# A change to a kernel

A Trainium2 kernel in Tile for eight cores. Each change is traced through the code before it is run; then its result is given, and at the end why.

## The inputs

From the reference program:

~~~python
kernel_name = 'mk_seq_preln_d1_jaxref_r8_f16ede'
~~~

The reference program's inputs, by name, type and shape, before any split over the cores:

~~~text
L0_attn_x: bfloat16 [8, 256, 256]
L0_attn_Wq: bfloat16 [256, 256]
L0_attn_bq: bfloat16 [256]
L0_attn_Wk: bfloat16 [256, 256]
L0_attn_bk: bfloat16 [256]
L0_attn_Wv: bfloat16 [256, 256]
L0_attn_bv: bfloat16 [256]
L0_attn_Wo: bfloat16 [256, 256]
L0_attn_bo: bfloat16 [256]
L0_ffn_router_w: bfloat16 [256, 8]
L0_ffn_w1: bfloat16 [8, 256, 1024]
L0_ffn_w2: bfloat16 [8, 512, 256]
L0_ffn_w_gate: bfloat16 [256, 1024]
L0_ffn_w_up: bfloat16 [256, 1024]
L0_ffn_w_down: bfloat16 [1024, 256]
~~~

## The kernel

This version passes the check below.

~~~python
import concourse.bass as bass
import concourse.tile as tile
from concourse import mybir
from concourse.dve_ops import TENSOR_MUL_SAT
from concourse.kernels.custom_comms.operand import get_peer_info
from concourse.libnrt import ArmIdentity
from concourse.masks import make_identity
AF = mybir.ActivationFunctionType
ALU = mybir.AluOpType
ET = mybir.EngineType
BF = mybir.dt.bfloat16
F16 = mybir.dt.float16
F32 = mybir.dt.float32
I32 = mybir.dt.int32
U32 = mybir.dt.uint32
GROUPS = [list(range(8))]
BIG = 3.0e38
def input_shard_spec():
    return {"L0_attn_x": (("core_a", "core_b", "hbm"), None, None)}
def kernel(tc: tile.TileContext, ins: dict, outs: list) -> None:
    nc = tc.nc
    out = outs[0]
    by_logical = {a.logical: a.pa for a in (ArmIdentity(k, n=128) for k in range(128))}
    x_d = ins["L0_attn_x"]
    with tc.sbuf_pool(name="w", bufs=1) as wp, tc.sbuf_pool(name="a", bufs=1) as ap, tc.sbuf_pool(
        name="t", bufs=3
    ) as tp, tc.psum_pool(name="ps", bufs=1) as ps, tc.manual_schedule(
        engines={ET.PE, ET.Activation, ET.DVE, ET.SP, ET.Pool}
    ):
        xt = ap.tile([128, 2, 256], BF, name="xt")
        wraw = {n: wp.tile([128, 2, 256], BF, name=f"wr_{n}") for n in "kvqo"}
        ball = ap.tile([128, 4, 256], BF, name="ball")
        nc.vector.memset(ball[:].bitcast(F32), 0.0)
        brow = {n: ball[:, i, :] for i, n in enumerate("kqvo")}
        wr = ap.tile([128, 2, 8], BF, name="wr")
        def load_w(n):
            nc.sync.dma_start(out=wraw[n][:], in_=ins[f"L0_attn_W{n}"][:, :].rearrange("(j p) d -> p j d", p=128))
        def load_b(n, eng):
            eng.dma_start(out=brow[n][0:1], in_=ins[f"L0_attn_b{n}"][:].unsqueeze(0))
        def load_k(name, src, nk):
            t = wp.tile([128, nk, src.shape[-1]], BF, name=name)
            nc.sync.dma_start(out=t[:], in_=src.rearrange("(k p) e -> p k e", p=128))
            return t
        nc.sync.dma_start(out=xt[:], in_=x_d[0].rearrange("(j p) d -> p j d", p=128))
        load_w("k")
        load_w("v")
        load_w("q")
        wg = load_k("wg", ins["L0_ffn_w_gate"][:, :], 2)
        load_b("q", nc.sync)
        load_w("o")
        load_b("o", nc.sync)
        nc.sync.dma_start(out=wr[:], in_=ins["L0_ffn_router_w"][:, :].rearrange("(k p) e -> p k e", p=128))
        wu = load_k("wu", ins["L0_ffn_w_up"][:, :], 2)
        w1, w2, wd = [], [], []
        for e in range(8):
            if e == 7:
                wd.append(load_k("wd0", ins["L0_ffn_w_down"][0:512, :], 4))
            w1.append(load_k(f"w1_{e}", ins["L0_ffn_w1"][e], 2))
            w2.append(load_k(f"w2_{e}", ins["L0_ffn_w2"][e], 4))
        wd.append(load_k("wd1", ins["L0_ffn_w_down"][512:1024, :], 4))
        zb = ap.tile([128, 512], BF, name="zb")
        nc.vector.memset(zb[:].bitcast(F32), 0.0)
        onesb = ap.tile([128, 256], BF, name="onesb")
        nc.vector.memset(onesb[:], 1.0)
        m1 = ap.tile([128, 1], F32, name="m1")
        nc.vector.memset(m1[:], -1.0)
        eps = ap.tile([128, 1], F32, name="eps")
        nc.vector.memset(eps[:], 1e-5)
        nc.scalar.preload_act_table_set("natural_log_exp_and_others")
        nc.vector.memset(ball[32:33, 0:2, :], 1.0)
        for n in "kv":
            load_b(n, nc.gpsimd)
        ident = ap.tile([128, 128], BF, name="ident")
        make_identity(nc, ident[:])
        uinc = ap.tile([128, 256], BF, name="uinc")
        nc.gpsimd.affine_select(uinc[:], onesb[:], pattern=[[1, 256]], compare_op=ALU.is_ge, fill=0.0, base=0, channel_multiplier=-1)
        ustr = ap.tile([128, 128], BF, name="ustr")
        nc.gpsimd.affine_select(ustr[:], onesb[:, 0:128], pattern=[[1, 128]], compare_op=ALU.is_gt, fill=0.0, base=0, channel_multiplier=-1)
        pair = [(0, 2), (1, 3), (6, 7)]
        def bank(where, shape=(128, 2, 256), dt=F32):
            return ps.tile(list(shape), dt, name=f"b{where}")
        def clear(t, n=1):
            for _ in range(n):
                nc.tensor.matmul(t[:].rearrange("p a b -> p (a b)"), lhsT=zb[:, 0:128], rhs=zb[:], start=True, stop=True)
        y5 = bank(5)
        clear(y5, 4)
        wT = {}
        wps = {}
        def transpose_w(n, where):
            wps[n] = bank(where, dt=BF)
            for et in range(2):
                for k in range(2):
                    nc.tensor.transpose(wps[n][:, k, et * 128:(et + 1) * 128], wraw[n][:, et, k * 128:(k + 1) * 128], ident[:])
            wT[n] = wp.tile([128, 2, 256], BF, name=f"wT_{n}")
        def stats(src, tag):
            st = tp.tile([128, 6], F32, name=f"st{tag}")
            nc.vector.bn_stats(st[:], src)
            mv = tp.tile([128, 2], F32, name=f"mv{tag}")
            nc.vector.bn_aggr(mv[:], st[:])
            rs = tp.tile([128, 1], F32, name=f"rs{tag}")
            ln = tp.tile([128, 1], F32, name=f"ln{tag}")
            nc.scalar.activation(ln[:], mv[:, 1:2], AF.Ln, bias=eps[:])
            nc.scalar.activation(rs[:], ln[:], AF.Exp, scale=-0.5)
            return mv, rs
        def norm(dst, src, mv, rs):
            nc.vector.tensor_scalar(dst, src, mv[:, 0:1], rs[:], ALU.subtract, ALU.mult)
        def tok(j):
            return slice(j * 128, (j + 1) * 128)
        def transpose_tok(src, j, where):
            p_ = bank(where, (128, 2, 128), BF)
            for k in range(2):
                nc.tensor.transpose(p_[:, k, :], src[:, j, k * 128:(k + 1) * 128], ident[:])
            return p_
        xn = ap.tile([128, 2, 256], BF, name="xn")
        xnT = ap.tile([128, 2, 256], BF, name="xnT")
        transpose_w("k", 0)
        clear(y5, 1)
        transpose_w("v", 2)
        mr = [stats(xt[:, j, :], "1") for j in range(2)]
        for j in range(2):
            norm(xn[:, j, :], xt[:, j, :], *mr[j])
        xp = [transpose_tok(xn, 0, 7), transpose_tok(xn, 1, 3)]
        nc.scalar.activation(wT["k"][:], wps["k"][:], AF.Copy)
        nc.vector.tensor_copy(xnT[:, :, tok(0)], xp[0][:])
        nc.vector.tensor_copy(xnT[:, :, tok(1)], xp[1][:])
        nc.scalar.activation(wT["v"][:], wps["v"][:], AF.Copy)
        transpose_w("q", 1)
        nc.vector.tensor_copy(wT["q"][:], wps["q"][:])
        f32t = lambda name: ap.tile([128, 2, 256], F32, name=name)
        ek, eq, phk, phq = f32t("ek"), f32t("eq"), f32t("phk"), f32t("phq")
        kv = ap.tile([128, 2, 256], BF, name="kv")
        def proj_tok(n, j, where):
            p_ = bank(where, (128, 256))
            for k in range(2):
                nc.tensor.matmul(p_[:], lhsT=xnT[:, k, tok(j)], rhs=wT[n][:, k, :], start=(k == 0), stop=False)
            nc.tensor.matmul(p_[:], lhsT=onesb[:, 0:128], rhs=brow[n], start=False, stop=True)
            return p_
        pk = [proj_tok("k", 0, 6)]
        pv = [proj_tok("v", 0, 4)]
        pk.append(proj_tok("k", 1, 0))
        pv.append(proj_tok("v", 1, 2))
        nc.scalar.activation(ek[:, 0, :], pk[0][:], AF.Exp, bias=m1[:])
        nc.scalar.activation(ek[:, 1, :], pk[1][:], AF.Exp, bias=m1[:])
        pq = []
        for et, where in enumerate((7, 1)):
            p_ = bank(where, (128, 256))
            for k in range(2):
                nc.tensor.matmul(p_[:], lhsT=wT["q"][:, k, tok(et)], rhs=xnT[:, k, :], start=(k == 0), stop=False)
            nc.tensor.matmul(p_[:], lhsT=brow["q"][:, tok(et)], rhs=onesb[:], start=False, stop=True)
            pq.append(p_)
        for i in range(2):
            nc.scalar.activation(eq[:, i, :], pq[i][:], AF.Exp, bias=m1[:])
        for j in range(2):
            nc.vector.scalar_tensor_tensor(phk[:, j, :], ek[:, j, :], 1.0, pk[j][:], ALU.min, ALU.max)
        for j in range(2):
            nc.vector.tensor_tensor(kv[:, j, :], phk[:, j, :], pv[j][:], ALU.mult)
        for et in range(2):
            nc.vector.scalar_tensor_tensor(phq[:, et, :], eq[:, et, :], 1.0, pq[et][:], ALU.min, ALU.max)
        transpose_w("o", 3)
        nc.scalar.activation(wT["o"][:], wps["o"][:], AF.Copy, scale=0.25)
        ctx = ap.tile([128, 2, 256], BF, name="ctx")
        pcs = [bank(6, (128, 256)), bank(4, (128, 256))]
        for et in range(2):
            nc.tensor.matmul(pcs[et][:], lhsT=kv[:, 0, tok(et)], rhs=uinc[:], start=True, stop=False)
            nc.tensor.matmul(pcs[et][:, 128:256], lhsT=kv[:, 1, tok(et)], rhs=uinc[:, 0:128], start=False, stop=True)
            nc.vector.tensor_tensor(ctx[:, et, :], phq[:, et, :], pcs[et][:], ALU.mult)
        x1 = ap.tile([128, 2, 256], F32, name="x1")
        px1 = [bank(0, (128, 256)), bank(2, (128, 256))]
        for j in range(2):
            nc.tensor.matmul(px1[j][:], lhsT=onesb[:, 0:128], rhs=brow["o"], start=True, stop=False)
            nc.tensor.matmul(px1[j][:], lhsT=ident[:], rhs=xt[:, j, :], start=False, stop=False)
        h = ap.tile([128, 2, 256], BF, name="h")
        hT = ap.tile([128, 2, 256], BF, name="hT")
        mr = []
        for j in range(2):
            for k in range(2):
                nc.tensor.matmul(px1[j][:], lhsT=ctx[:, k, tok(j)], rhs=wT["o"][:, k, :], start=False, stop=(k == 1))
            mr.append(stats(px1[j][:], "2"))
        for j in range(2):
            norm(h[:, j, :], px1[j][:], *mr[j])
        nc.scalar.preload_act_table_set("silu_and_others")
        clear(y5, 7)
        y4 = bank(4)
        clear(y4, 1)
        ytiles = [y4, y5]
        xp = [transpose_tok(h, 0, 7), transpose_tok(h, 1, 3)]
        for j in range(2):
            nc.vector.tensor_copy(hT[:, :, tok(j)], xp[j][:])
        for j in range(2):
            nc.scalar.activation(x1[:, j, :], px1[j][:], AF.Copy)
        iota8 = ap.tile([128, 2, 2, 8], F32, name="iota8")
        nc.gpsimd.iota(iota8[:], pattern=[[0, 4], [1, 8]], base=0, channel_multiplier=0, allow_small_or_imprecise_dtypes=True)
        iota = ap.tile([128, 512], F16, name="iota")
        nc.gpsimd.iota(iota[:], pattern=[[1, 512]], base=0, channel_multiplier=0, allow_small_or_imprecise_dtypes=True)
        xall = ap.tile([128, 2, 768], BF, name="xall")
        nc.gpsimd.memset(xall[:, :, 512:768], 0.0)
        every = [ap.tile([128, 8, 256], BF, name=f"every{j}") for j in range(2)]
        pl = bank(7, (128, 2, 8))
        for j in range(2):
            for k in range(2):
                nc.tensor.matmul(pl[:, j, :], lhsT=hT[:, k, j * 128:(j + 1) * 128], rhs=wr[:, k, :], start=(k == 0), stop=(k == 1))
        mx = ap.tile([128, 2, 8], F32, name="mx")
        ix = ap.tile([128, 2, 8], U32, name="ix")
        for j in range(2):
            nc.vector.max(mx[:, j, :], pl[:, j, :])
        for j in range(2):
            nc.vector.max_index(ix[:, j, :], mx[:, j, :], pl[:, j, :])
        oh = ap.tile([128, 2, 2, 8], F32, name="oh")
        gt = ap.tile([128, 2, 2, 8], F32, name="gt")
        ixb = ix[:, :, 0:2].rearrange("p j c -> p c j").unsqueeze(3).broadcast_to([128, 2, 2, 8])
        nc.vector.tensor_tensor(oh[:], iota8[:], ixb, ALU.is_equal)
        nc.vector.tensor_tensor(gt[:], iota8[:], ixb, ALU.is_gt)
        mg = ap.tile([128, 2, 2, 8], BF, name="mg")
        nc.vector.tensor_tensor(mg[:, :, 0, :], oh[:, 0], oh[:, 1], ALU.add)
        nc.vector.tensor_tensor(mg[:, :, 1, :], gt[:, 0], gt[:, 1], ALU.add)
        dl = ap.tile([128, 2], F32, name="dl")
        nc.vector.tensor_tensor(dl[:], mx[:, :, 0], mx[:, :, 1], ALU.subtract)
        th = ap.tile([128, 2], F32, name="th")
        nc.scalar.activation(th[:], dl[:], AF.Tanh, scale=0.5)
        acts = ap.tile([128, 8, 256], BF, name="acts")
        glu_pending = []
        def glu_mm(m, u):
            g = bank(m // 2 % 2)
            for dst, w in ((g, wg), (u, wu)):
                for i in range(2):
                    for k in range(2):
                        c = (m + i) * 128
                        nc.tensor.matmul(dst[:, i, :], lhsT=w[:, k, c:c + 128], rhs=hT[:, k, :], start=(k == 0), stop=(k == 1))
            sg = tp.tile([128, 2, 256], BF, name="sg", bufs=4)
            nc.scalar.activation(sg[:], g[:], AF.Silu)
            glu_pending.append((m, sg, u))
        def glu_mul():
            m, sg, u = glu_pending.pop(0)
            nc.vector.tensor_tensor(acts[:, m:m + 2, :], sg[:], u[:], ALU.mult)
        glu_mm(0, bank(2))
        pp = bank(7, (128, 2, 8))
        pc = bank(6, (1, 2, 8))
        for j in range(2):
            nc.tensor.matmul(pc[:].rearrange("p a b -> p (a b)"), lhsT=onesb[:, 0:1], rhs=mg[:, j].rearrange("p a b -> p (a b)"), start=(j == 0), stop=(j == 1))
        first = True
        for j in range(2):
            mms = [(ustr, mg[:, j, 0, :]), (onesb, mg[:, 0, 1, :]), (onesb, mg[:, 1, 1, :])]
            if j:
                mms.append((onesb, mg[:, 0, 0, :]))
            for w, r in mms:
                nc.tensor.matmul(pp[:, j, :], lhsT=w[:, 0:128], rhs=r, start=first, stop=False, skip_group_check=True)
                first = False
        tab = ap.tile([1, 2, 8], I32, name="tab")
        nc.vector.tensor_scalar(tab[:, 0, :], pc[:, 0, :], 1.0, None, ALU.max)
        nc.vector.tensor_copy(tab[:, 1, :], pc[:, 1, :])
        slot = ap.tile([128, 2, 2], F32, name="slot")
        sl = ap.tile([128, 2, 2, 8], F32, name="sl")
        nc.vector.tensor_tensor(sl[:], oh[:], pp[:].unsqueeze(1).broadcast_to([128, 2, 2, 8]), ALU.mult)
        nc.vector.tensor_reduce(slot[:], sl[:], mybir.AxisListType.X, ALU.add)
        P = ap.tile([128, 2, 512], BF, name="P")
        pj = [[ap.tile([128, 512], BF, name=f"pj{j}{c}") for c in range(2)] for j in range(2)]
        for j in range(2):
            for c in range(2):
                nc.vector.tensor_scalar(pj[j][c][:], iota[:], slot[:, c, j:j + 1], None, ALU.is_equal)
            (nc.vector if j else nc.gpsimd).tensor_tensor(P[:, j, :], pj[j][0][:], pj[j][1][:], ALU.add)
        s12 = ap.tile([128, 2, 2], BF, name="s12")
        nc.vector.tensor_scalar(s12[:, 0, :], th[:], 0.5, 0.5, ALU.mult, ALU.add)
        nc.vector.tensor_scalar(s12[:, 1, :], th[:], -0.5, 0.5, ALU.mult, ALU.add)
        def load(row, eng, lo, hi):
            return nc.values_load_multi_w_load_instructions(
                tab[0:1, row, :], [eng], min_val=lo, max_val=hi,
                skip_runtime_bounds_check_because="counts and offsets of 512 sorted pairs")[1]
        glu_mm(2, bank(3))
        glu_mm(4, y4)
        ndv = load(0, ET.DVE, 1, 256)
        odv = load(1, ET.DVE, 0, 512)
        glu_mul()
        glu_mul()
        npl = load(1, ET.Pool, 0, 512)
        nac = load(0, ET.Activation, 1, 256)
        oac = load(1, ET.Activation, 0, 512)
        npe = load(0, ET.PE, 1, 256)
        sh, sa, sd = [], [], []
        for regs, eng, n, pat in ((sh, nc.tensor, npe, lambda v: [(1, v)]), (sa, nc.scalar, nac, lambda v: [(1, v), (256, 2)]),
                                  (sd, nc.vector, ndv, lambda v: [(256, 2), (1, v)])):
            regs += [eng.shape_register(e) for e in range(8)]
            for e in range(0, 8, 4):
                eng.move_shape(regs[e:e + 4], [pat(n[i]) for i in range(e, e + 4)])
        px = [bank(6, (128, 512)), bank(7, (128, 512))]
        for j in (1, 0):
            for k in range(2):
                nc.tensor.matmul(px[k][:], lhsT=h[:, j, k * 128:(k + 1) * 128], rhs=P[:, j, :], start=(j == 1), stop=(j == 0))
        nc.scalar.activation(xall[:, 0, 0:512], px[0][:], AF.Copy)
        nc.scalar.activation(xall[:, 1, 0:512], px[1][:], AF.Copy)
        glu_mul()
        glu_mm(6, y5)
        xe, acte = [None] * 8, [None] * 8
        yb = [ap.tile([128, 768], BF, name=f"yb{k}") for k in range(2)]
        def rows_in(e):
            xe[e] = tp.tile([128, 2, 256], BF, name="xe")
            if e < 2:
                nc.vector.tensor_copy(xe[e][:], xall[:, :, bass.ds(odv[e], 256)])
            else:
                nc.gpsimd.tensor_copy(xe[e][:], xall[:, :, bass.ds(npl[e], 256)])
        turns = [(0, 1), (0, 1), (2, 0), (1, 2), (0, 1), (2, 0), (1, 0), (1, 0)]
        def expert_in(e):
            act = acte[e] = tp.tile([128, 4, 256], BF, name="acte")
            for m in range(0, 4, 2):
                g, u = (bank(i) for i in pair[turns[e][m // 2]])
                for dst, c0 in ((g, 0), (u, 512)):
                    for i in range(2):
                        for k in range(2):
                            c = c0 + (m + i) * 128
                            nc.tensor.matmul(
                                dst[:, i, :].shape_from_register(sh[e]), lhsT=w1[e][:, k, c:c + 128],
                                rhs=xe[e][:, k, :].shape_from_register(sh[e]), start=(k == 0), stop=(k == 1))
                sg = tp.tile([128, 2, 256], BF, name="sg", bufs=4)
                nc.scalar.activation(sg[:].shape_from_register(sa[e]), g[:].shape_from_register(sa[e]), AF.Silu)
                av, uv, sv = (t.rearrange("p i n -> p n i").shape_from_register(sd[e]) for t in (act[:, m:m + 2, :], u[:], sg[:]))
                nc.vector.custom_op(TENSOR_MUL_SAT, out=av, in0=uv, in1=sv, s0=BIG, s1=-BIG)
        def expert_out(e):
            y = [t[:, e % 2, :] for t in ytiles]
            for k in range(2):
                for m in range(4):
                    nc.tensor.matmul(y[k].shape_from_register(sh[e]), lhsT=w2[e][:, m, k * 128:(k + 1) * 128],
                                     rhs=acte[e][:, m, :].shape_from_register(sh[e]), start=(m == 0), stop=(m == 3))
            nc.scalar.activation(yb[0][:, bass.ds(oac[e], 256)], y[0], AF.Copy)
            if e % 2 or e == 6:
                nc.vector.tensor_copy(yb[1][:, bass.ds(odv[e], 256)], y[1])
            else:
                nc.scalar.activation(yb[1][:, bass.ds(oac[e], 256)], y[1], AF.Copy)
        rows_in(0)
        rows_in(1)
        rows_in(2)
        pst = [bank(i, (128, 2, 256), BF) for i in (6, 7)]
        for s in range(4):
            for j in range(2):
                nc.tensor.transpose(pst[s // 2][:, s % 2, tok(j)], P[:, j, s * 128:(s + 1) * 128], ident[:])
        ST = ap.tile([128, 4, 256], BF, name="ST")
        sw = ap.tile([128, 4], F32, name="sw")
        ys = ap.tile([128, 4, 256], BF, name="ys")
        glu_mul()
        nc.scalar.activation(ST[:, 0:2, :], pst[0][:], AF.Copy)
        expert_in(0)
        nc.vector.tensor_copy(ST[:, 2:4, :], pst[1][:])
        pf = None
        def down(i, j):
            for m in range(4):
                nc.tensor.matmul(pf[j][:], lhsT=acts[:, 4 * i + m, tok(j)], rhs=wd[i][:, m, :], start=(i == 0 and m == 0), stop=False, skip_group_check=True)
        def y_rows(i):
            for s in (2 * i, 2 * i + 1):
                p_ = bank(s % 2, (128, 256), BF)
                for k in range(2):
                    nc.tensor.transpose(p_[:, k * 128:(k + 1) * 128], yb[k][:, s * 128:(s + 1) * 128], ident[:])
                if s % 2:
                    nc.vector.tensor_scalar(ys[:, s, :], p_[:], sw[:, s:s + 1], None, ALU.mult)
                else:
                    nc.scalar.activation(ys[:, s, :], p_[:], AF.Copy, scale=sw[:, s:s + 1])
        def scatter(i, j):
            for s in (2 * i, 2 * i + 1):
                nc.tensor.matmul(pf[j][:], lhsT=ST[:, s, tok(j)], rhs=ys[:, s, :], start=False, stop=(s == 3), skip_group_check=True)
        for e in range(7):
            if 0 < e < 6:
                rows_in(e + 2)
            if e < 6:
                expert_in(e + 1)
                expert_out(e)
            if e == 4:
                psw = bank(7, (128, 4))
                for s in range(4):
                    for i in range(4):
                        nc.tensor.matmul(psw[:, s:s + 1], lhsT=pj[i // 2][i % 2][:, s * 128:(s + 1) * 128], rhs=s12[:, i % 2, i // 2:i // 2 + 1],
                                         start=(s == 0 and i == 0), stop=False, skip_group_check=True)
        pf = [bank(6, (128, 256)), bank(7, (128, 256))]
        expert_out(6)
        nc.vector.tensor_copy(sw[:], psw[:])
        expert_in(7)
        down(0, 0)
        y_rows(0)
        expert_out(7)
        scatter(0, 0)
        down(1, 0)
        y_rows(1)
        mine = [ap.tile([128, 256], BF, name=f"mine{j}") for j in range(2)]
        down(0, 1)
        scatter(1, 0)
        nc.vector.tensor_tensor(mine[0][:], pf[0][:], x1[:, 0, :], ALU.add)
        scatter(0, 1)
        down(1, 1)
        scatter(1, 1)
        nc.vector.tensor_tensor(mine[1][:], pf[1][:], x1[:, 1, :], ALU.add)
        with tc.collective(replica_groups=GROUPS, shared_outs=[t[:] for t in every], sems=2) as cc:
            for arm in tc.SwitchCoreId([ET.Pool, ET.SP], n=128):
                r = arm.logical % 8
                root = by_logical[arm.logical - r]
                if r == 0:
                    cc.wait_entry_barrier(synchronizes=[])
                    peers = [by_logical[arm.logical + i] for i in range(1, 8)]
                    total = sum(bin(get_peer_info(p, root).peer_dma_mask).count("1") for p in peers)
                    for j in range(2):
                        cc.wait_inc(cc.sems[j], total, acquire=[every[j][:]])
                    for j in range(2):
                        o = out[:, tok(j), :].rearrange("r p d -> p r d")
                        nc.sync.dma_start(out=o[:, 0, :], in_=mine[j][:])
                        nc.sync.dma_start(out=o[:, 1:8, :], in_=every[j][:, 1:8, :])
                else:
                    to = get_peer_info(arm.pa, root)
                    for j in range(2):
                        cc.remote_dma(every[j][:, r, :], mine[j][:], remote_sem=cc.sems[j], pid=to.peer_pid,
                                      routing_id=to.peer_routing_id, dma_engine_mask=to.peer_dma_mask)
~~~

## The check

Each version is built for the chip and then run in the instruction-level simulator with its race detector on. The run must end, and the outputs must be finite and agree with the reference within bounds. A version can fail by a data race, a semaphore race, a deadlock, NaN or inf, wrong values, a read of memory that it has not written, or a refusal by the build. The simulator fills memory that was never written with NaN and refuses most reads of bytes that still belong to an earlier tile. Tile gives a tile its slot at its first write; tiles of one tag take their slots in the order in which the code first writes them, while other ready work may be reordered; a deadlock over slots is found when the kernel is built. The race detector takes semaphore waits and drains, with what follows from them, as order. Queue order serves between TensorE's matmuls and transposes, except in the row-tile case below; on another engine it does not order a compute instruction's write after an earlier compute instruction's read, whatever the distance. It also counts as data races, when nothing orders them, two engines on one PSUM bank and 32-partition quadrant, reads included; two matmuls from different row tiles of one tiling mode into one bank and quadrant; and two Pool instructions in which different Q7 cores both read or both write the same 16 partitions, the cores being counted from each operand's start partition. A wait on an engine's compute instruction covers its earlier compute instructions. Most reads of SBUF or PSUM bytes last written under another tensor's name are refused, padding included.

## Change 1, to the kernel above

~~~diff
--- before.py
+++ after.py
@@ -64,18 +64,14 @@
         nc.vector.memset(onesb[:], 1.0)
         m1 = ap.tile([128, 1], F32, name="m1")
         nc.vector.memset(m1[:], -1.0)
-        eps = ap.tile([128, 1], F32, name="eps")
-        nc.vector.memset(eps[:], 1e-5)
-        nc.scalar.preload_act_table_set("natural_log_exp_and_others")
+        mhalf = ap.tile([128, 1], F32, name="mhalf")
+        nc.vector.memset(mhalf[:], -0.5)
+        nc.scalar.preload_act_table_set("exp_and_others")
         nc.vector.memset(ball[32:33, 0:2, :], 1.0)
         for n in "kv":
             load_b(n, nc.gpsimd)
         ident = ap.tile([128, 128], BF, name="ident")
         make_identity(nc, ident[:])
-        uinc = ap.tile([128, 256], BF, name="uinc")
-        nc.gpsimd.affine_select(uinc[:], onesb[:], pattern=[[1, 256]], compare_op=ALU.is_ge, fill=0.0, base=0, channel_multiplier=-1)
-        ustr = ap.tile([128, 128], BF, name="ustr")
-        nc.gpsimd.affine_select(ustr[:], onesb[:, 0:128], pattern=[[1, 128]], compare_op=ALU.is_gt, fill=0.0, base=0, channel_multiplier=-1)
         pair = [(0, 2), (1, 3), (6, 7)]
         def bank(where, shape=(128, 2, 256), dt=F32):
             return ps.tile(list(shape), dt, name=f"b{where}")
@@ -95,12 +91,12 @@
         def stats(src, tag):
             st = tp.tile([128, 6], F32, name=f"st{tag}")
             nc.vector.bn_stats(st[:], src)
+            return st
+        def scales(st, tag):
             mv = tp.tile([128, 2], F32, name=f"mv{tag}")
             nc.vector.bn_aggr(mv[:], st[:])
             rs = tp.tile([128, 1], F32, name=f"rs{tag}")
-            ln = tp.tile([128, 1], F32, name=f"ln{tag}")
-            nc.scalar.activation(ln[:], mv[:, 1:2], AF.Ln, bias=eps[:])
-            nc.scalar.activation(rs[:], ln[:], AF.Exp, scale=-0.5)
+            nc.gpsimd.scalar_tensor_tensor(rs[:], mv[:, 1:2], 1e-5, mhalf[:], ALU.add, ALU.pow)
             return mv, rs
         def norm(dst, src, mv, rs):
             nc.vector.tensor_scalar(dst, src, mv[:, 0:1], rs[:], ALU.subtract, ALU.mult)
@@ -116,9 +112,16 @@
         transpose_w("k", 0)
         clear(y5, 1)
         transpose_w("v", 2)
-        mr = [stats(xt[:, j, :], "1") for j in range(2)]
-        for j in range(2):
-            norm(xn[:, j, :], xt[:, j, :], *mr[j])
+        sts = [stats(xt[:, 0, :], "1")]
+        mr = [scales(sts[0], "1")]
+        sts.append(stats(xt[:, 1, :], "1"))
+        norm(xn[:, 0, :], xt[:, 0, :], *mr[0])
+        mr.append(scales(sts[1], "1"))
+        norm(xn[:, 1, :], xt[:, 1, :], *mr[1])
+        uinc = ap.tile([128, 256], BF, name="uinc")
+        nc.gpsimd.affine_select(uinc[:], onesb[:], pattern=[[1, 256]], compare_op=ALU.is_ge, fill=0.0, base=0, channel_multiplier=-1)
+        ustr = ap.tile([128, 128], BF, name="ustr")
+        nc.gpsimd.affine_select(ustr[:], onesb[:, 0:128], pattern=[[1, 128]], compare_op=ALU.is_gt, fill=0.0, base=0, channel_multiplier=-1)
         xp = [transpose_tok(xn, 0, 7), transpose_tok(xn, 1, 3)]
         nc.scalar.activation(wT["k"][:], wps["k"][:], AF.Copy)
         nc.vector.tensor_copy(xnT[:, :, tok(0)], xp[0][:])
@@ -135,10 +138,8 @@
                 nc.tensor.matmul(p_[:], lhsT=xnT[:, k, tok(j)], rhs=wT[n][:, k, :], start=(k == 0), stop=False)
             nc.tensor.matmul(p_[:], lhsT=onesb[:, 0:128], rhs=brow[n], start=False, stop=True)
             return p_
-        pk = [proj_tok("k", 0, 6)]
-        pv = [proj_tok("v", 0, 4)]
-        pk.append(proj_tok("k", 1, 0))
-        pv.append(proj_tok("v", 1, 2))
+        pk = [proj_tok("k", 0, 6), proj_tok("k", 1, 0)]
+        pv = [proj_tok("v", 0, 4), proj_tok("v", 1, 2)]
         nc.scalar.activation(ek[:, 0, :], pk[0][:], AF.Exp, bias=m1[:])
         nc.scalar.activation(ek[:, 1, :], pk[1][:], AF.Exp, bias=m1[:])
         pq = []
@@ -158,6 +159,7 @@
             nc.vector.scalar_tensor_tensor(phq[:, et, :], eq[:, et, :], 1.0, pq[et][:], ALU.min, ALU.max)
         transpose_w("o", 3)
         nc.scalar.activation(wT["o"][:], wps["o"][:], AF.Copy, scale=0.25)
+        nc.scalar.preload_act_table_set("silu_and_others")
         ctx = ap.tile([128, 2, 256], BF, name="ctx")
         pcs = [bank(6, (128, 256)), bank(4, (128, 256))]
         for et in range(2):
@@ -175,10 +177,11 @@
         for j in range(2):
             for k in range(2):
                 nc.tensor.matmul(px1[j][:], lhsT=ctx[:, k, tok(j)], rhs=wT["o"][:, k, :], start=False, stop=(k == 1))
-            mr.append(stats(px1[j][:], "2"))
-        for j in range(2):
-            norm(h[:, j, :], px1[j][:], *mr[j])
-        nc.scalar.preload_act_table_set("silu_and_others")
+            sts = stats(px1[j][:], "2")
+            mr.append(scales(sts, "2"))
+            if j == 0:
+                norm(h[:, 0, :], px1[0][:], *mr[0])
+        norm(h[:, 1, :], px1[1][:], *mr[1])
         clear(y5, 7)
         y4 = bank(4)
         clear(y4, 1)
@@ -357,9 +360,8 @@
         for e in range(7):
             if 0 < e < 6:
                 rows_in(e + 2)
-            if e < 6:
-                expert_in(e + 1)
-                expert_out(e)
+            expert_in(e + 1)
+            expert_out(e)
             if e == 4:
                 psw = bank(7, (128, 4))
                 for s in range(4):
@@ -367,9 +369,7 @@
                         nc.tensor.matmul(psw[:, s:s + 1], lhsT=pj[i // 2][i % 2][:, s * 128:(s + 1) * 128], rhs=s12[:, i % 2, i // 2:i // 2 + 1],
                                          start=(s == 0 and i == 0), stop=False, skip_group_check=True)
         pf = [bank(6, (128, 256)), bank(7, (128, 256))]
-        expert_out(6)
         nc.vector.tensor_copy(sw[:], psw[:])
-        expert_in(7)
         down(0, 0)
         y_rows(0)
         expert_out(7)
~~~

### Trace

1. Hunks in order.
 - a: `eps` becomes `mhalf` ([128,1] F32, -0.5). The first table preload becomes `exp_and_others`. `uinc`/`ustr` leave this place.
 - b: `stats` returns `st`. The new `scales` makes `mv` and `rs`, with one Pool `scalar_tensor_tensor` replacing the Ln and Exp; the tag `ln` goes.
 - c: the first norm is interleaved per token half; `uinc`/`ustr` are now made after it on Pool.
 - d: the projection order becomes k0, k1, v0, v1 in banks 6, 0, 4, 2.
 - e: the `silu_and_others` preload moves up behind `wT["o"]`.
 - f: the second norm is interleaved; the old preload line goes.
 - g: the loop calls `expert_in(e + 1); expert_out(e)` for e=6 too, and the two calls after it go.

2. Names in hunks a and b. Does anything still read `eps` or a tile `ln`? The only reader of `eps` was `bias=eps[:]`, and the only reader of `ln` was the Exp line; both are deleted. `mhalf` is filled on all 128 partitions by `nc.vector.memset(mhalf[:], -0.5)` before any call of `scales`. `mv` is written by `bn_aggr` and `rs` by Pool before `norm`. No unwritten operand appears.

3. Legality of the new Pool line: `nc.gpsimd.scalar_tensor_tensor(rs[:], mv[:, 1:2], 1e-5, mhalf[:], ALU.add, ALU.pow)`. The Trainium skill's PSUM page says that GpSimd cannot touch PSUM. Here `mv`, `mhalf` and `rs` come from `tp` and `ap`, both SBUF pools, even in the second norm, where only `bn_stats` on DVE reads `px1`. All three operands are F32, [128,1], start partition 0. Whether the builder accepts `pow` on this engine in this instruction is not settled by any printed line, and the Trainium skill does not say. This remains an open risk under H.

4. Arithmetic. The form is (in0 op0 scalar) op1 in1, as `phk` uses it: (ek min 1.0) max pk. So `rs` = (var + 1e-5)^(-0.5), the same quantity as exp(-0.5·ln(var+1e-5)). A variance is not negative, so the base stays positive and no NaN arises. `norm` still subtracts `mv[:, 0:1]` and multiplies by `rs`.

5. Could the engines wait in a ring in hunk c? DVE: bn_stats0, bn_aggr0, bn_stats1, norm0, bn_aggr1, norm1. Pool: ident, rs0, rs1, uinc, ustr. norm0 waits for rs0, which needs bn_aggr0, earlier on DVE. rs1 needs bn_aggr1, which follows norm0; norm0 needs only rs0, ahead of rs1 on Pool. norm1 needs rs1. The chain goes forward only. Tags `st1`, `mv1` and `rs1` each have two tiles against `bufs=3`, so no slot is awaited.

6. Moved `uinc` and `ustr`. First readers: `rhs=uinc[:]` in the ctx loop and `ustr` in the `pp` block, both later in the code. Their input `onesb` is memset earlier. `ident` stays in its place, ahead of `transpose_w("k", 0)`. Do Pool neighbours clash by Q7 core? rs0, rs1 and both selects use operands starting at partition 0, so core k owns the same 16 partitions in each; no different cores meet on one group.

7. Hunk d. Tag b6 is first used by k0. Bank 0 last held `wps["k"]`, read by ACT into `wT["k"]`; bank 2 held `wps["v"]`, read into `wT["v"]`. PE order is now k0 (b6), k1 (b0), v0 (b4), v1 (b2). ACT order is wT k, wT v, ek0, ek1. k1 waits for the wT k copy, v0 and v1 for the wT v copy; neither copy waits for a projection. The lists are still `pk=[b6,b0]`, `pv=[b4,b2]`, so `kv[:, j, :]` pairs halves correctly. The four accumulation groups lie in four banks, so no `start` clears a neighbour's bits.

8. Tables. Between the first preload and the moved one, ACT runs Copy and Exp only: `wT` copies, `ek`, `eq`. The moved line follows the last Exp (`eq`) and the `wT["o"]` Copy. After it come Copy, Tanh and Silu; Exp and Ln no longer occur on ACT. The skill lists exp as the anchor of `exp_and_others` and copy as filler in every set. No activation falls on the wrong side of the move.

9. Hunk f. DVE: bn_stats(px1[0]), aggr, norm h0, bn_stats(px1[1]), aggr, norm h1. `h0` reads bank 0 while PE may write `px1[1]` in bank 2, a different bank. Does ACT's `x1` Copy of bank 0 meet norm h0? Both access the same tile `px1[0]`, and Tile serializes two engines on one bank within a tensor. PE's `px1` matmuls wait on `ctx` and `wT["o"]`, not on h, so Pool's rs step adds no cycle. `mr = []` is still set before this loop, so `*mr[0]` is the new pair.

10. Hunk g, by hand. e=0: in(1), out(0). e=4: rows_in(6), in(5) with turns (2,0), banks 6/7 then 0/2; out(4), then `psw` in bank 7. e=5: rows_in(7), in(6) with (1,0), banks 1/3 then 0/2; out(5). e=6: `0 < e < 6` is false, so no rows_in(8); in(7) with (1,0), banks 1/3 then 0/2; out(6). Index e+1 reaches 7, within the eight entries of `turns`, `w1` and `xe`.

11. Is `psw` harmed before its copy? in(6) and in(7) avoid banks 6 and 7. The next b7 tile is `pf[1]`, first written in `down(0, 1)`, after `nc.vector.tensor_copy(sw[:], psw[:])`. That copy now follows in(7) and out(6) on DVE, and `sw` is first read in `y_rows(0)`. Order holds.

12. Slots under the reordering. `acte` has 3 slots: acte[7] takes that of acte[4], last read by out(4), already issued. When in(7) is issued, only acte[6] is still unread. `xe[7]` was written at e=5 in the slot of xe[4], read by in(4) at e=3. `sg` has four slots; each is freed by its own multiplication. No PE instruction waits on something later on PE.

13. Overlapping windows of `yb`. Each out writes 256 columns from `oac[e]`/`odv[e]`, so a later expert must overwrite the tail of an earlier one. The order is still out(5), out(6), then `y_rows(0)`, then out(7). Swapping in(7) with out(6) touches no `yb` bytes. out(6) fills `y[:, 0, :]` and out(7) `y[:, 1, :]`, with readers tracked per tile.

14. Weighing. No ring, stale bank, unwritten byte or wrong table was found. The riskiest new access is Pool's read of `mv[:, 1:2]` and `mhalf`; order is closed by `bn_aggr(mv[:], st[:])` and the early memset, and placement by the SBUF pools. What stays uncertain is acceptance of `ALU.pow` in a Pool `scalar_tensor_tensor`, a build matter. The forecast is that the version passes, with H the likeliest alternative.

Verdict before the run: it passes the check (chance of passing: 80 in 100).

### Result

The version was refused by the build.

~~~text
ValueError: I-206: Engine Pool is invalid for TensorScalarPtr instruction. Must be DVE. A scalar_tensor_tensor runs only on the Vector engine (DVE), and the compiler refuses the program. Use nc.vector.scalar_tensor_tensor
~~~

## Trying a fix

Step 3 names the instruction but asks only about `pow`. The message refuses it as a whole: TensorScalarPtr, from `nc.gpsimd.scalar_tensor_tensor` in `scales`, runs on DVE alone. The two operations have to be split, the sum on DVE and the power in a Pool `tensor_tensor`.

~~~diff
--- before.py
+++ after.py
@@ -97,5 +97,7 @@
             nc.vector.bn_aggr(mv[:], st[:])
             rs = tp.tile([128, 1], F32, name=f"rs{tag}")
-            nc.gpsimd.scalar_tensor_tensor(rs[:], mv[:, 1:2], 1e-5, mhalf[:], ALU.add, ALU.pow)
+            ve = tp.tile([128, 1], F32, name=f"ve{tag}")
+            nc.vector.tensor_scalar(ve[:], mv[:, 1:2], 1e-5, None, ALU.add)
+            nc.gpsimd.tensor_tensor(rs[:], ve[:], mhalf[:], ALU.pow)
             return mv, rs
         def norm(dst, src, mv, rs):
~~~

Pool no longer gets the refused instruction, and `tensor_tensor` already runs there for `P`. The new `ve` tags replace the `ln` tags in count and size, so space is as before. The sum follows `bn_aggr` on DVE and each norm waits for Pool, so no ring arises. The main risk is a refusal of `ALU.pow` itself; faults hidden behind the first refusal are less likely. Chance of passing: 77 in 100.

The patched version passed the check.

The run confirms that a Pool `tensor_tensor` with `ALU.pow` passes the check, as do the other hunks together, though none was tested alone; the patched version was not run on a chip. The patch cures the fault for the check. It gives up a single fused instruction and puts the sum on DVE as an extra step. The sum could also be tried on Pool, beside the power, which no run shown tested.

## Why change 1 failed

The rule comes from the message: a `scalar_tensor_tensor` runs only on DVE. It concerns the pair of engine and instruction, and names neither the operands nor `ALU.pow`. Before the change nothing broke it: `phk` and `phq` use `nc.vector.scalar_tensor_tensor`, and the root of the variance ran on ACT through Ln and Exp, with no Pool step.

On a chip. The build refuses this version, so no program exists and nothing reaches a chip.

The trace in hindsight. Step 3 met the right line but put its doubt on whether `pow` is accepted "on this engine in this instruction" and left that open. The instruction itself was not asked about: every `scalar_tensor_tensor` in the passing kernel is on `nc.vector`, while the compute calls written out on `nc.gpsimd` there are `affine_select`, `iota`, `memset`, `tensor_copy` and `tensor_tensor`. The new line was the first use of this one on Pool, which was visible before the run. That absence proves nothing alone, but it marked the weakest point, and 80 was too high for it. The patched version passes with `pow` on Pool in a `tensor_tensor`, and the message does not name `pow`, so nothing shown makes `pow` the obstacle. Step 14 carried the same misplaced doubt into the forecast. Step 3 also says that in the second norm only `bn_stats` on DVE reads `px1`; that is false, since `norm` on DVE and the `x1` Copy on ACT read it too. Pool still reads no PSUM there, so this did not cause the refusal.

The changes traced in steps 6 to 13 are kept in the patched version, which passed with them. The DVE order in steps 5 and 9 gains one sum after each `bn_aggr`, and the chain still runs forward only.

To carry over. When a change moves arithmetic to another engine, check first that the instruction itself is allowed on that engine, before its operands and ALU operations; `scalar_tensor_tensor` must be on DVE, while the patched version runs the add on DVE as `tensor_scalar` and the power on Pool as `tensor_tensor`.
